# A change to a kernel

A Trainium2 kernel in raw Bass. Each change is traced through the code before it is run; then its result is given, and at the end why.

## The inputs

From the reference program:

~~~python
kernel_name = 'mk_gnn_resnorm_d1_gnn_r8_7ff9af'
~~~

The reference program's inputs, by name, type and shape:

~~~text
x: float32 [1250, 768]
src: int32 [40000]
dst: int32 [40000]
edge_type_3: int32 [40000]
L0_gnn_W1: float32 [3, 768, 768]
L0_gnn_q1: float32 [768, 4]
L0_gnn_k1: float32 [768, 4]
L0_gnn_b1: float32 [768]
L0_gnn_W2: float32 [3, 768, 768]
L0_gnn_q2: float32 [768, 1]
L0_gnn_k2: float32 [768, 1]
L0_gnn_b2: float32 [768]
~~~

## The kernel

This version passes the check below. Parts that the changes do not touch are left out, as marked.

~~~python
from contextlib import ExitStack
import concourse.bass as bass
from concourse import mybir
P = 128
F32 = mybir.dt.float32
F32R = mybir.dt.float32r
BF16 = mybir.dt.bfloat16
I32 = mybir.dt.int32
U32 = mybir.dt.uint32
U16 = mybir.dt.uint16
ALU = mybir.AluOpType
ACT = mybir.ActivationFunctionType
AX = mybir.AxisListType.X
SLOPE = 0.2
Z_EPS = 1e-16
LN_EPS = 1e-5
# ... lines 17 to 22 left out
def rgat(nc, x, src, dst, etype, W1, q1, k1, b1, W2, q2, k2, b2, out):
    N, F = x.shape
    E = src.shape[0]
    R = W1.shape[0]
    H = q1.shape[1]
    HD = F // H
    KT = F // P
    NT = (N + P - 1) // P
    NP = NT * P
    TAIL = N - (NT - 1) * P
    RS = R * NT
# ... lines 34 to 36 left out
    HF = F // 2
    EP = 125
    EC = E // EP
    NW = NP // WIN
    SW = NW // 2
    WM = RS * WIN
    RUNL = RUN * P
    NROW = E // GRAN
    PADL = RUNL
# ... lines 46 to 57 stand in the diff
        def sb(name, shape, dt=F32):
            return ctx.enter_context(nc.sbuf_tensor(name, shape, dt))
# ... lines 60 to 65 stand in the diff
        zm = sb("zm", [P, 512], BF16)
        i_m = sb("i_m", [P, WM], BF16)
        i_s = sb("i_s", [P, P], BF16)
# ... lines 69 to 74 left out
        qk2t = sb("qk2t", [P, NT, QC2])
        ks2 = sb("ks2", [P, NT, R])
# ... lines 77 to 82 left out
        b1b = sb("b1b", [P, F])
        b2b = sb("b2b", [P, F])
        code = sb("code", [P, EC])
        small = sb("small", [P, 64])
        smalli = sb("smalli", [P, 8], U32)
        ARENA = 22432
        ar = sb("arena", [P, ARENA])
        arena_at = nc.sbuf_base - ARENA * 4
        ps = [ctx.enter_context(nc.psum_tensor(f"ps{i}", [P, 512], F32)) for i in range(8)]
        def cut(at, n):
            assert at + n <= ARENA, (at, n)
            return ar[:, at:at + n]
        WS = KT * F
        wslot = [cut(i * WS, WS).rearrange("p (k f) -> p k f", k=KT) for i in range(2)]
        pos = [2 * WS]
        def take(n):
            pos[0] += n
            return cut(pos[0] - n, n)
# ... lines 101 to 119 left out
        pos[0] = 2 * WS
# ... lines 121 to 125 left out
        pos[0] = 0
        NX = 5
        e1 = [take(2 * DH).rearrange("p (h d) -> p h d", h=2) for _ in range(5)]
        e2 = [take(2 * DH).rearrange("p (h d) -> p h d", h=2) for _ in range(2)]
        xring = [take(XB) for _ in range(NX)]
        hst = take(DT * HF).rearrange("p (t f) -> p t f", t=DT)
        hmn = take(DT * HF).rearrange("p (t f) -> p t f", t=DT)
        abr_at = pos[0]
        abr = take(R * 4 * DH).rearrange("p (r c d) -> p r c d", r=R, c=4)
        def take_r(name, n):
# ... lines 136 to 185 stand in the diff
            v = Layer()
            v.H, v.qv, v.wqk, v.qk, v.ks, v.mk, v.mx, v.ab, v.C, v.abd, v.n = H, qv, wqk, qk, ks, mk, mx, ab, C, abd, n
            v.side = H if H > 1 else R
            return v
        L1 = layer(H, qv1, wqk1, qk1t, ks1, mk1, mx1, ab1, QC, ab_d, 0)
        L2 = layer(1, qv2, wqk2, qk2t, ks2, mk2, mx2, ab2, QC2, ab2_d, 1)
        L1.M, L1.cneg, L1.rows = Mk, cneg, Mk[0][:, 0, :]
        L2.M, L2.cneg, L2.rows = [Mk2, Mk2], cneg2, Mk2[:, 0, :]
        WOFF = [0, 3, 6]
# ... lines 195 to 202 stand in the diff
        PAIRS = NW // 2
        LOGITS_AT = R * KT + 2
        T_AT = LOGITS_AT + NT
# ... lines 206 to 210 left out
        XG = 4
        NB_X = 3 * KT
        def bank1(g, i):
# ... lines 214 to 229 stand in the diff
            return w_in[n % 2], 16 * (n // 2 + 1)
        def used(n):
            lay, r = n // 6, n % 3
            if n % 6 < 3:
                return S["wq_done"], (lay * R + r + 1) * KT
            return S["t_done"], (lay * R + r + 1) * NT
        block = ctx.enter_context(nc.Block())
        @block.sync
        def _(sp):
            for t, a in ((dsti, dst), (srci, src), (eti, etype)):
                sp.dma_start(t[0:EP, :], a.rearrange("(p c) -> p c", p=EP)).then_inc(S["edges_in"], 16)
            for q, k, t in ((q1, k1, qv1), (q2, k2, qv2)):
                h = t.shape[2] // 2
                sp.dma_start(t[:, :, 0:h], q.rearrange("(k p) h -> p k h", p=P), allow_slow_non_contiguous=True).then_inc(S["qv_in"], 16)
                sp.dma_start(t[:, :, h:2 * h], k.rearrange("(k p) h -> p k h", p=P), allow_slow_non_contiguous=True).then_inc(S["qv_in"], 16)
            sp.wait_ge(S["code_ready"], 1)
# ... lines 246 to 285 left out
            def load_ab1(g, r):
                hp, dh = group1(g)
                c = r * 8 + hp * 4
                sp.dma_start(abr[:, r, :, :], ab_d[c:c + 4, dh * DH:(dh + 1) * DH].partition_broadcast(P)).then_inc(ab_in[r], 16)
# ... lines 290 to 293 left out
            for g in range(NG1):
                hp, dh = group1(g)
                for r in range(R):
                    with sp.Fori(0, NT // NX) as j:
                        for i in range(NX):
                            sp.wait_ge(S["a_used"], j * NX + ((g * R + r) * NT + i + 1))
                            sp.dma_start(xring[i], xr_d[bass.ds(j * NX + (r * NT + i), 1), hp].squeeze(0)).then_inc(xr_in[i], 16)
                    sp.wait_ge(S["e_ready"], (g * R + r + 1) * NT)
                    if g + 1 < NG1:
                        load_ab1(g + 1, r)
# ... lines 304 to 355 stand in the diff
            pool.wait_ge(S["pool_ready"], 1)
            io = dict(allow_small_or_imprecise_dtypes=True)
            nc.gpsimd.affine_select(out=ident[:, :], in_=ident[:, :], compare_op=ALU.not_equal, fill=1.0,
                                    base=0, pattern=[[-1, P]], channel_multiplier=1).then_inc(S["consts"], 1)
            nc.gpsimd.iota(wrow, [[1, NW]], base=0, channel_multiplier=0, **io).then_inc(S["consts"], 1)
            nc.gpsimd.iota(small[:, 0:2], [[SW, 2]], base=0, channel_multiplier=1, **io).then_inc(S["consts"], 1)
            nc.gpsimd.memset(onesf[:, :], 1.0).then_inc(S["consts"], 1)
            nc.gpsimd.iota(wid, [[SW, 2], [0, RUN], [1, SW]], base=0, channel_multiplier=0, **io).then_inc(S["consts"], 1)
            nc.gpsimd.iota(i_m[:, :], [[1, WM]], base=0, channel_multiplier=0, **io).then_inc(S["consts"], 1)
            nc.gpsimd.iota(i_s[:, :], [[1, P]], base=0, channel_multiplier=0, **io).then_inc(S["consts"], 1)
            nc.gpsimd.memset(zm[:, :], 0.0).then_inc(S["consts"], 1)
            pool.wait_ge(S["code_out"], 32)
            pool.wait_ge(S["row_ready"], 1)
            for s in range(2):
                nc.gpsimd.indirect_dma_start(rowb[0:SW, s, :], None, code_d[0:E].rearrange("(p c) -> p c", c=EC),
                                             bass.IndirectOffsetOnAxis(smalli[0:SW, s:s + 1], 0)).then_inc(S["rows_in"], 16)
            pool.wait_ge(S["off_ready"], 1)
            pool.wait_ge(S["runs_out"], 16)
            for s in range(2):
                nc.gpsimd.indirect_dma_start(runb[0:SW, s, :], None, runs_d[:, :],
                                             bass.IndirectOffsetOnAxis(smalli[0:SW, 2 + s:3 + s], 0)).then_inc(S["runs_in"], 16)
            pool.wait_ge(S["wq_done"], R * KT)
            for s in range(2):
                nc.gpsimd.memset(stg1[s].rearrange("p a (h c) -> p a h c", h=2)[:, :, :, HD], 1.0).then_inc(S["ones_in"], 1)
            for g in range(NG1 - 1):
                pool.wait_ge(S["h_sum"], DT * (g + 1))
                nc.gpsimd.tensor_scalar(hmn, hst, 0.0, None, ALU.min).then_inc(S["h_lin"], 1)
                nc.gpsimd.tensor_scalar(hst, hst, 0.0, -1.0, ALU.max, ALU.add).then_inc(S["h_max"], 1)
                pool.wait_ge(S["h_max"], g + 1)
# ... lines 385 to 398 stand in the diff
            n = 0
            for t0 in range(0, NT, XG):
                for kt in range(KT):
                    w = min(XG, NT - t0) * P
                    act.wait_ge(S["x_tr"], n + 1)
                    nc.scalar.activation(xT[:, kt, t0 * P:t0 * P + w], ps[n % 2][:, 0:w], copy).then_inc(S["xt_ready"], 1)
                    n += 1
            def wq_out(lay, i):
                act.wait_ge(S["wq_done"], lay.n * R * KT + i + 1)
                r, kt = i // KT, i % KT
                o = lay.wqk[:, kt, :].rearrange("p (a r h) -> p a r h", a=2, r=R)[:, :, r, :]
                nc.scalar.activation(o, ps[6 + i % 2][:, 0:2 * lay.H].rearrange("p (a h) -> p a h", a=2), copy).then_inc(S["wq_ready"], 1)
# ... lines 411 to 474 left out
            for g in range(NG1):
                hp, dh = group1(g)
                for r in range(R):
                    act.wait_ge(ab_in[r], 16 * (g + 1))
                    for t in range(NT):
                        step = g * RS + r * NT + t
                        act.wait_ge(S["a_used"], step + 1)
                        act.wait_ge(S["e2_free"], step + 1)
# ... lines 483 to 486 left out
                        last.then_inc(S["e_ready"], 1)
                        if (r, t) == (0, 7) and g:
                            exp_min(g - 1)
                        if r == R - 1 and t in HT_OUT_AT and g:
                            ht_out(g - 1, HT_OUT_AT.index(t))
            def w2_upper(h, i):
                o = slice(i * WH // 2, (i + 1) * WH // 2)
                act.wait_ge(S["w2_in"], 16 * (h + 1))
                if h >= 2:
# ... lines 496 to 512 stand in the diff
                act.wait_ge(S["h_lin"], NG1 + c)
                nc.scalar.activation(hmn[:, :, c * P:(c + 1) * P], hmn[:, :, c * P:(c + 1) * P], ACT.Exp).then_inc(S["h_exp"], 1)
# ... lines 515 to 562 stand in the diff
            pe.wait_ge(S["consts"], 8)
            pe.wait_ge(S["ranks"], 1)
            for s in range(2):
                last = mm(ps[7][0:SW, s:s + 1], G[0:EP, s * SW:(s + 1) * SW], onesf[0:EP, 0:1], start=True, stop=True)
            last.then_inc(S["ranks"], 1)
            n = 0
            for t0 in range(0, NT, XG):
                if t0 == 0:
                    pe.wait_ge(S["x_in"], 16)
# ... lines 572 to 586 left out
            def wt_transposes(lay, i):
                r, kt = i // KT, i % KT
# ... lines 589 to 619 left out
            def transform_tile(r, t, kt):
                i = r * NT + t
                if kt == 0:
                    if t == 0:
                        pe.wait_ge(*landed(WOFF[1] + r))
                    if i >= 2:
                        pe.wait_ge(S["t_evac"], i - 1)
                    else:
                        pe.wait_ge(S["wt_ready"], R * KT)
                for b in range(2):
                    last = mm(ps[2 + 2 * (t % 2) + b][:, 0:HF], xT[:, kt, t * P:(t + 1) * P],
                              weights(WOFF[1] + r)[:, kt, b * HF:(b + 1) * HF], start=kt == 0, stop=kt == KT - 1)
                if kt == KT - 1:
                    last.then_inc(S["t_done"], 1)
            def transform(r, t0=0):
                for t in range(t0, NT):
                    for kt in range(KT):
                        transform_tile(r, t, kt)
            def unit(u):
                h = u // NT
# ... lines 640 to 650 stand in the diff
            mm(ps[7][0:1, 0:1], small[:, 8:9], onesf[:, 0:1], start=True, stop=True).then_inc(S["flag_tot"], 1)
            pe.sem_inc(S["c_done"], 2)
# ... lines 653 to 737 left out
            pe.sem_inc(S["a_used"], RING)
            pe.wait_ge(S["ab_rows"], 1)
            pe.wait_ge(S["wt_ready"], 2 * R * KT)
            for g in range(NG1):
# ... lines 742 to 747 left out
                def step(r, t):
# ... lines 749 to 765 left out
            pe.wait_ge(S["ht_ready"], 3 * NG1)
            for t in range(NT):
                logits(L2, t)
            for u in range(NU):
# ... lines 770 to 772 left out
                if u == AB2_AT:
                    ab_transposes(L2, 2 * R * KT)
# ... lines 775 to 796 stand in the diff
            links = [0]
            def link(ins):
                links[0] += 1
                ins.then_inc(S["chain"], 1)
                dve.wait_ge(S["chain"], links[0])
            V.memset(x_sb[:, NT - 1, :], 0.0).then_inc(S["x_zero"], 1)
            V.memset(f1[0:1, 0:PADL], float(2047 * CODE_DST)).then_inc(S["chain"], 1)
            links[0] += 1
            dve.wait_ge(S["edges_in"], 48)
            link(V.scalar_tensor_tensor(tmpf[0:EP, :], eti[0:EP, :], float(CODE_TYPE), srci[0:EP, :], ALU.mult, ALU.add))
            link(V.scalar_tensor_tensor(code[0:EP, :], dsti[0:EP, :], float(CODE_DST), tmpf[0:EP, :], ALU.mult, ALU.add))
            dve.sem_inc(S["code_ready"], 1)
            dve.wait_ge(S["consts"], 8)
            link(V.tensor_scalar(wrow, wrow, float(WIN * CODE_DST), None, ALU.mult))
            link(V.tensor_scalar(small[:, 2:4], small[:, 0:2], float(WIN * CODE_DST), None, ALU.mult))
            V.tensor_scalar(G[0:EP, :], wrow[0:EP, :], code[0:EP, 0:1], None, ALU.is_gt).then_inc(S["ranks"], 1)
            dve.wait_ge(S["ranks"], 2)
            link(V.tensor_scalar(small[0:SW, 4:6], ps[7][0:SW, 0:2], -1.0, 0.0, ALU.add, ALU.max))
            V.tensor_copy(smalli[0:SW, 0:2], small[0:SW, 4:6]).then_inc(S["row_ready"], 1)
# ... lines 816 to 882 left out
                dve.sem_inc(S["chain"], fb_links)
# ... lines 884 to 943 left out
            dve.sem_inc(S["e2_free"], 2)
            dve.wait_ge(S["bias_in"], 32)
            def attention1(g, r, t):
                hp, dh = group1(g)
                step = r * NT + (g * RS + t)
                dve.wait_ge(S["e_ready"], step + 1)
                V.tensor_tensor(e1[t % 5], e1[t % 5], e2[t % 2], ALU.max).then_inc(S["e2_free"], 1)
                dve.wait_ge(S["e2_free"], step + 3)
                cc = Ct[:, r * NT + t, dh * DH:(dh + 1) * DH].unsqueeze(1) if isinstance(r, int) else \
                    Ct[:, bass.ds(r * NT + t, 1), dh * DH:(dh + 1) * DH]
                V.scalar_tensor_tensor(e1[t % 5], e1[t % 5], 1.0, cc.broadcast_to([P, 2, DH]), ALU.min, ALU.mult).then_inc(S["a_ready"], 1)
# ... lines 955 to 970 left out
            for g in range(NG1):
# ... lines 972 to 975 left out
                with dve.Fori(1, R) as r:
                    for t in range(NT):
                        attention1(g, r, t)
            def w2_lower(h, i):
                o = slice(i * WH // 2, (i + 1) * WH // 2)
                dve.wait_ge(S["w2_hi_ready"], 2 * h + i + 1)
                V.tensor_tensor(w2_lo[h % 2][:, o], w2raw[:, o], w2_hi[h % 2][:, o], ALU.subtract).then_inc(S["w2_ready"], 1)
# ... lines 983 to 990 stand in the diff
            dve.wait_ge(S["h_sum"], DT * NG1)
            for c in range(3):
                o = slice(c * P, (c + 1) * P)
                V.tensor_scalar(hmn[:, :, o], hst[:, :, o], 0.0, None, ALU.min).then_inc(S["h_lin"], 1)
            for c in range(3):
                o = slice(c * P, (c + 1) * P)
                link(V.tensor_scalar(hst[:, :, o], hst[:, :, o], 0.0, -1.0, ALU.max, ALU.add))
# ... lines 998 to 1005 stand in the diff
                    dve.wait_ge(S["mk_step"], RS * H + i - 1)
                V.tensor_scalar(cneg2[i % 2], Ct[:, i, :], 0.0, -BIG, ALU.is_equal, ALU.mult).then_inc(S["mk_cneg"], 1)
            def maximum2(i):
# ... lines 1009 to 1011 left out
                if i + 1 < RS:
                    mask2(i + 1)
                dve.wait_ge(S["mk_cneg"], RS + i + 1)
                k = qk2t[:, t, R + r:R + r + 1]
                if t == 0:
                    last = V.tensor_scalar(Mk2[:, r, :], cneg2[i % 2], k, None, ALU.add)
                else:
                    dve.wait_ge(S["mk_step"], RS * H + i)
# ... lines 1020 to 1027 stand in the diff
                    maximum2(i)
                    i += 1
                if MK2_AT <= u < MK2_AT + NT // 2:
                    for t in range(2):
# ... lines 1032 to 1107 stand in the diff
    import numpy as _np
    import concourse.bacc as _bacc
    from concourse import mybir as _mybir
# ... lines 1111 to 1113 left out
    for name in _INS:
        a = _np.ascontiguousarray(inputs[name])
        arrays[f"in_{name}"] = a
        args.append(nc.dram_tensor(f"in_{name}", a.shape, _mybir.dt.from_np(a.dtype), kind="ExternalInput").ap())
# ... lines 1118 to 1121 left out
~~~

## The check

Each version is built for the chip and then run in the instruction-level simulator with its race detector on. The run must end, and the outputs must be finite and agree with the reference within bounds. A version can fail by a data race, a semaphore race, a deadlock, NaN or inf, wrong values, a read of memory that it has not written, or a refusal by the build. The simulator fills memory that was never written with NaN and refuses most reads of bytes that still belong to an earlier tile.

## Change 1, to the kernel above

~~~diff
--- before.py
+++ after.py
@@ -46,12 +46,18 @@
     XB = 2 * (HD + 1)
     DH = NP // 2
     DT = NT // 2
-    XW = F + 2
+    XW = 2 * F
+    NPART = 3
+    PART = -(-N // (2 * NPART)) * 2
+    PARTS = [(i * PART, min((i + 1) * PART, N)) for i in range(NPART)]
+    NSUB = -(-PART // P)
+    SUB = -(-PART // NSUB)
+    SUBS = [[(d, min(d + SUB, d1)) for d in range(d0, d1, SUB)] for d0, d1 in PARTS]
     assert EP * EC == E and R == 3 and H == 4 and WM * 2 <= 512 and NW <= 2 * P and HD * 2 == HF
     code_d = nc.dram_tensor("code_d", [E + PADL], F32).ap()
     runs_d = nc.dram_tensor("runs_d", [NROW, RUNL], F32).ap()
     xr_d = nc.dram_tensor("xr_d", [RS, 2, P, XB], F32).ap()
-    xr2_d = nc.dram_tensor("xr2_d", [RS, P, XW], F32).ap()
+    xr2_d = nc.dram_tensor("xr2_d", [RS, P, 2, F], F32).ap()
     ab_d = nc.dram_tensor("ab_d", [QC, NP], F32).ap()
     ab2_d = nc.dram_tensor("ab2_d", [QC2, NP], F32).ap()
     with ExitStack() as ctx:
@@ -60,6 +66,7 @@
         def sem(name):
             return ctx.enter_context(nc.semaphore(name))
         Ct = sb("Ct", [P, RS, NP], U16)
+        xT_at = nc.sbuf_base
         xT = sb("xT", [P, KT, NP])
         ident = sb("ident", [P, P])
         onesf = sb("onesf", [P, 2])
@@ -136,50 +143,56 @@
             pos[0] += -pos[0] % 8
             take(n)
             return nc.alloc_sbuf_tensor_at(name, [P, n], F32R, offset=arena_at + (pos[0] - n) * 4)
+        NXT = 3
         WH = KT * HF
         w2raw = cut(abr_at, WH)
         pos[0] = abr_at + WH
         w2_hi, w2_lo = [take_r("w2_hi0", WH)], [take_r("w2_lo0", WH)]
-        stg2_at = ARENA - 2 * (HF + 2)
-        assert pos[0] <= stg2_at
-        stg2 = [cut(stg2_at + i * (HF + 2), HF + 2) for i in range(2)]
+        stg2 = [take_r("stg2_0", XW // 2)]
+        assert pos[0] <= ARENA
         pos[0] = 0
         w2_hi.append(take_r("w2_hi1", WH))
         w2_lo.append(take_r("w2_lo1", WH))
-        xt_hi = [take_r(f"xt_hi{i}", F) for i in range(2)]
-        xt_lo = [take_r(f"xt_lo{i}", F) for i in range(2)]
+        xt_hi = [take_r(f"xt_hi{i}", F) for i in range(NXT)]
+        xt_lo = [take_r(f"xt_lo{i}", F) for i in range(NXT)]
         Mk2 = take(R * NP).rearrange("p (h d) -> p h d", h=R)
-        cneg2 = [take(NP // 2).bitcast(BF16) for _ in range(2)]
+        cneg2 = [take(NP // 2).bitcast(BF16), b1b[:, 0:NP // 2].bitcast(BF16)]
+        stg2.append(take_r("stg2_1", XW // 2))
+        stg2 = [s[:, :].rearrange("p (a f) -> p a f", a=2) for s in stg2]
         assert pos[0] <= abr_at
         pos[0] = 0
-        GT = 4
-        ost = take(GT * F).rearrange("p (t f) -> p t f", t=GT)
-        xres = take(GT * F).rearrange("p (t f) -> p t f", t=GT)
-        g1 = [take(512) for _ in range(2)]
-        g2 = [take(512) for _ in range(2)]
-        g_hi = [take_r(f"g_hi{i}", 512) for i in range(2)]
-        g_lo = [take_r(f"g_lo{i}", 512) for i in range(2)]
-        x_hi = [take_r(f"x_hi{i}", XW + XW % 8) for i in range(2)]
-        x_lo = [take_r(f"x_lo{i}", XW + XW % 8) for i in range(2)]
-        st6 = take(GT * 12).rearrange("p (t s) -> p t s", t=GT)
-        mv = take(GT * 2).rearrange("p (t s) -> p t s", t=GT)
+        xres = take(NSUB * F).rearrange("p (t f) -> p t f", t=NSUB)
+        oT = take(KT * PART).rearrange("p (k d) -> p k d", k=KT)
+        g1 = [take(PART) for _ in range(2)]
+        g2 = [take(PART) for _ in range(2)]
+        zacc = [take(PART) for _ in range(2)]
+        NG = 3
+        g_hi = [take_r(f"g_hi{i}", PART) for i in range(NG)]
+        g_lo = [take_r(f"g_lo{i}", PART) for i in range(NG)]
+        st6 = take(NSUB * 12).rearrange("p (t s) -> p t s", t=NSUB)
+        ost = take(NSUB * F).rearrange("p (t f) -> p t f", t=NSUB)
+        mv = small[:, 40:40 + NSUB * 2].rearrange("p (t s) -> p t s", t=NSUB)
         assert pos[0] <= abr_at
         pos[0] = abr_at
-        ab2r = take(R * 2 * 512).rearrange("p (r c d) -> p r c d", r=R, c=2)
-        x2ring = [take(XW) for _ in range(NX)]
-        assert pos[0] <= stg2_at
-        names = """edges_in x_in qv_in bias_in consts x_zero code_ready code_out runs_out ranks row_ready rows_in
+        ab2r = take(R * 2 * PART).rearrange("p (r c d) -> p r c d", r=R, c=2)
+        NXA = 2
+        x2ring = [take_r(f"x2a{i}", XW) for i in range(NXA)]
+        assert pos[0] <= abr_at + 3 * WH
+        x2ring += [nc.alloc_sbuf_tensor_at(f"x2b{i}", [P, XW], F32R, offset=xT_at + i * XW * 4) for i in range(KT * NP // XW)]
+        NX2 = len(x2ring)
+        names = """x2_hi_ready am_ready z_acc ot_act ot_dve o_tr edges_in x_in qv_in bias_in consts x_zero code_ready code_out runs_out ranks row_ready rows_in
         off_ready runs_in run_tr flag_sum flag_tot flag_ready x_tr xt_ready wt_tr wt_ready wq_done wq_ready
         qk_done qk_ready oh c_done c_ready fb_built fb_used fb_done fb_free fb_c fb_evac t_done t_evac
         ones_in mk_step mk_cneg mk_tr mk_red ab_ready ab_tr ab_rows ab_out e_ready e2_free a_ready a_used
         h_sum h_max o_sum h_lin h_exp h_ready h_tr ht_ready o_var o_std o_ready o_out chain pool_ready
-        x_hi_ready x2_free xb_ready o_norm x_rest w2_in w2_hi_ready w2_ready xt_hi_ready xt_lo_ready""".split()
+        xb_ready o_norm x_rest w2_in w2_hi_ready w2_ready xt_hi_ready xt_lo_ready""".split()
         S = {n: sem(n) for n in names}
         w_in = [sem(f"w_in{i}") for i in range(2)]
         xr_out = [sem(f"xr_out{i}") for i in range(2)]
         xr_in = [sem(f"xr_in{i}") for i in range(NX)]
         ab_in = [sem(f"ab_in{i}") for i in range(R)]
         xres_in = sem("xres_in")
+        x2_in = [sem(f"x2_in{i}") for i in range(NX2)]
         class Layer:
             pass
         def layer(H, qv, wqk, qk, ks, mk, mx, ab, C, abd, n):
@@ -195,8 +208,10 @@
         NU = 2 * RS
         W2_AT = [3, 5]
         MK2_AT, AB2_AT = 47, 54
-        GROUPS = [(0, 4), (4, 7), (7, 10)]
-        BASE = [0, 0, 6]
+        NB2 = 4
+        LAST = NPART - 1
+        OUT_AT = [2, 4, 6, 8]
+        STAT_AT = 10
         NG1 = 4
         NST = NG1 * RS
         RING = NX
@@ -214,16 +229,16 @@
             return ps[(DT * g + i) % 8]
         def ht_banks(g):
             return bank1(g + 1, DT), bank1(g + 1, DT + 1)
-        def bank2(g, i, b):
-            return ps[(BASE[g] + 2 * i + b) % 8]
+        def unit_bank(u):
+            return ps[2 + u % NB2]
+        def row_banks(g, i):
+            return ((ps[6], ps[7]), (ps[0], ps[1]), (ps[2], ps[3]), (ps[4], ps[5]))[i if g == LAST else 0]
         def group1(g):
             return g % 2, g // 2
-        def store_out(sp, g):
-            t0, t1 = GROUPS[g]
-            for t in range(t0, t1):
-                m = TAIL if t == NT - 1 else P
-                sp.wait_ge(S["o_ready"], t + 1)
-                sp.dma_start(out[t * P:t * P + m, :], ost[0:m, t - t0, :]).then_inc(S["o_out"], 16)
+        def store_out(sp, g, i):
+            d0, d1 = SUBS[g][i]
+            sp.wait_ge(S["o_ready"], g * NSUB + i + 1)
+            sp.dma_start(out[d0:d1, :], ost[0:d1 - d0, i, :]).then_inc(S["o_out"], 16)
         def weights(n):
             return wslot[n % 2]
         def landed(n):
@@ -304,52 +319,57 @@
                     elif r == 0:
                         load_w2(0)
             def load_ab2(g, r):
-                t0, t1 = GROUPS[g]
-                w = (t1 - t0) * P
-                sp.dma_start(ab2r[:, r, :, 0:w], ab2_d[r * 2:r * 2 + 2, t0 * P:t1 * P].partition_broadcast(P)).then_inc(ab_in[r], 16)
+                d0, d1 = PARTS[g]
+                sp.dma_start(ab2r[:, r, :, 0:d1 - d0], ab2_d[r * 2:r * 2 + 2, d0:d1].partition_broadcast(P)).then_inc(ab_in[r], 16)
+            def load_x2(i):
+                n = i % RS
+                if i < RS and n % NT == 0:
+                    for p in range(2):
+                        sp.wait_ge(xr_out[p], 16 * (RS // 2 + (n // NT + 1) * NT))
+                if i >= NX2:
+                    sp.wait_ge(S["a_used"], RING + NST + i - NX2 + 1)
+                sp.dma_start(x2ring[i % NX2][:, :].bitcast(F32).rearrange("p (a f) -> p a f", a=2), xr2_d[n]).then_inc(x2_in[i % NX2], 16)
             load_w2(1)
             for u in range(NU):
                 n, b = u // (2 * NT) * NT + u % NT, u // NT % 2
                 sp.wait_ge(S["t_evac"], RS + u + 1)
-                w = HF + 2 - 2 * b
-                sp.dma_start(xr2_d[n][:, b * (HF + 2):b * (HF + 2) + w], stg2[u % 2][:, 0:w]).then_inc(xr_out[u % 2], 16)
+                sp.dma_start(xr2_d[n][:, :, b * HF:(b + 1) * HF], stg2[u % 2].bitcast(F32)).then_inc(xr_out[u % 2], 16)
                 if u % NT == W2_AT[-1] + 1 and u // NT + 2 < 2 * R:
                     load_w2(u // NT + 2)
                 if u == AB2_AT + 1:
                     ab_store(L2)
                     for r in range(R):
                         load_ab2(0, r)
-                if u == NU - 4:
-                    for i in range(2):
-                        sp.wait_ge(xr_out[i], 16 * (RS // 2 + NT))
-                    for i in range(NX):
-                        sp.dma_start(x2ring[i], xr2_d[i]).then_inc(xr_in[i], 16)
-            def load_x(g):
-                for t in range(*GROUPS[g]):
-                    m = TAIL if t == NT - 1 else P
-                    sp.dma_start(xres[0:m, t - GROUPS[g][0], :], x[t * P:t * P + m, :]).then_inc(xres_in, 16)
-            for g, (t0, t1) in enumerate(GROUPS):
-                for r in range(R):
-                    if (g, r) == (0, 1):
-                        for i in range(2):
-                            sp.wait_ge(xr_out[i], 16 * (RS // 2 + NU // 2))
-                    with sp.Fori(1 if (g, r) == (0, 0) else 0, NT // NX) as j:
-                        for i in range(NX):
-                            sp.wait_ge(S["x2_free"], j * NX + ((g * R + r) * NT + i + 1))
-                            sp.dma_start(x2ring[i], xr2_d[bass.ds(j * NX + (r * NT + i), 1)].squeeze(0)).then_inc(xr_in[i], 16)
-                    if g + 1 < len(GROUPS):
-                        sp.wait_ge(S["e_ready"], NST + (g * R + r + 1) * NT)
-                        load_ab2(g + 1, r)
-                    if r == 0:
+                    for i in range(NXA):
+                        load_x2(i)
+            sp.wait_ge(S["xt_lo_ready"], NU)
+            for i in range(NXA, NX2):
+                load_x2(i)
+            def load_x(g, i):
+                d0, d1 = SUBS[g][i]
+                sp.dma_start(xres[0:d1 - d0, i, :], x[d0:d1, :]).then_inc(xres_in, 16)
+            for g in range(NPART):
+                for j in range(RS):
+                    if g * RS + j + NX2 < NPART * RS:
+                        load_x2(g * RS + j + NX2)
+                    if j == 12:
                         if g:
-                            sp.wait_ge(S["o_sum"], t0)
+                            sp.wait_ge(S["o_sum"], NSUB * g)
                         else:
                             sp.wait_ge(S["t_done"], RS + NU)
-                        load_x(g)
-                    if r == 1 and g:
-                        store_out(sp, g - 1)
-            store_out(sp, len(GROUPS) - 1)
-            sp.wait_ge(S["o_out"], 16 * NT)
+                        for i in range(NSUB):
+                            load_x(g, i)
+                    if j >= NT and j % NT == 0 and g < LAST:
+                        sp.wait_ge(S["e_ready"], NST + g * RS + j)
+                        load_ab2(g + 1, j // NT - 1)
+                    if j == 0 and g:
+                        sp.wait_ge(S["e_ready"], NST + g * RS)
+                        load_ab2(g, R - 1)
+                    if g and 22 <= j < 22 + NSUB:
+                        store_out(sp, g - 1, j - 22)
+            for i in range(NSUB):
+                store_out(sp, LAST, i)
+            sp.wait_ge(S["o_out"], 16 * NSUB * NPART)
         @block.gpsimd
         def _(pool):
             nc.gpsimd.memset(ident[:, :], 0.0).then_inc(S["pool_ready"], 1)
@@ -385,14 +405,22 @@
                 pool.wait_ge(S["h_exp"], g + 1)
                 nc.gpsimd.tensor_tensor(hst, hst, hmn, ALU.add).then_inc(S["h_ready"], 1)
             pool.wait_ge(S["h_tr"], 3 * NG1)
-            for s in range(2):
-                nc.gpsimd.memset(stg2[s][:, HF:HF + 2], 1.0).then_inc(S["ones_in"], 1)
             pool.wait_ge(S["bias_in"], 32)
-            for g, (t0, t1) in enumerate(GROUPS):
-                pool.wait_ge(xres_in, 16 * t1)
-                for t in range(t0, t1):
-                    m = TAIL if t == NT - 1 else P
-                    nc.gpsimd.tensor_tensor(xres[0:m, t - t0, :], xres[0:m, t - t0, :], b2b[0:m, :], ALU.add).then_inc(S["xb_ready"], 1)
+            for g, (d0, d1) in enumerate(PARTS):
+                z = zacc[g % 2][:, 0:d1 - d0]
+                for j in range(RS):
+                    n = g * RS + j
+                    pool.wait_ge(S["am_ready"], n + 1)
+                    if j == 0:
+                        nc.gpsimd.tensor_copy(z, g1[n % 2][:, 0:d1 - d0]).then_inc(S["z_acc"], 1)
+                    else:
+                        pool.wait_ge(S["z_acc"], n)
+                        nc.gpsimd.tensor_tensor(z, z, g1[n % 2][:, 0:d1 - d0], ALU.add).then_inc(S["z_acc"], 1)
+                    if j >= 18 and j % 2 == 0 and (j - 18) // 2 < NSUB:
+                        i = (j - 18) // 2
+                        k = SUBS[g][i][1] - SUBS[g][i][0]
+                        pool.wait_ge(xres_in, 16 * NSUB * (g + 1))
+                        nc.gpsimd.tensor_tensor(xres[0:k, i, :], xres[0:k, i, :], b2b[0:k, :], ALU.add).then_inc(S["xb_ready"], 1)
         @block.scalar
         def _(act):
             copy = ACT.Copy
@@ -496,17 +524,15 @@
                     act.wait_ge(S["t_done"], RS + (h - 1) * NT)
                 nc.scalar.activation(w2_hi[h % 2][:, o], w2raw[:, o], copy).then_inc(S["w2_hi_ready"], 1)
             def xt_upper(u):
-                if u >= 2:
-                    act.wait_ge(S["t_done"], RS + u - 1)
+                if u >= NXT:
+                    act.wait_ge(S["t_done"], RS + u - NXT + 1)
                 t = u % NT
-                nc.scalar.activation(xt_hi[u % 2][:, :].rearrange("p (k s) -> p k s", k=KT), xT[:, :, t * P:(t + 1) * P], copy).then_inc(S["xt_hi_ready"], 1)
+                nc.scalar.activation(xt_hi[u % NXT][:, :].rearrange("p (k s) -> p k s", k=KT), xT[:, :, t * P:(t + 1) * P], copy).then_inc(S["xt_hi_ready"], 1)
             def unit_out(u):
                 act.wait_ge(S["t_done"], RS + u + 1)
-                if u == 0:
-                    act.wait_ge(S["ones_in"], 4)
                 if u >= 2:
                     act.wait_ge(xr_out[u % 2], 16 * (RS // 2 + u // 2))
-                nc.scalar.activation(stg2[u % 2][:, 0:HF], ps[2 + u % 2][:, 0:HF], copy).then_inc(S["t_evac"], 1)
+                nc.scalar.activation(stg2[u % 2][:, 0, :], unit_bank(u)[:, 0:HF], copy).then_inc(S["x2_hi_ready"], 1)
             for i in range(2):
                 w2_upper(0, i)
             for c in range(3):
@@ -515,48 +541,56 @@
             for c in range(3):
                 ht_out(NG1 - 1, c)
             act.wait_ge(S["ht_ready"], 3 * NG1)
-            xt_upper(0)
-            xt_upper(1)
+            for u in range(NXT):
+                xt_upper(u)
             logits(L2)
-            for u in range(2, NU + 1):
-                if u < NU:
-                    xt_upper(u)
-                    if u % NT in W2_AT and u // NT + 1 < 2 * R:
-                        w2_upper(u // NT + 1, W2_AT.index(u % NT))
-                if u == 2:
-                    unit_out(0)
-                unit_out(u - 1)
-                if u == AB2_AT + 1:
+            for u in range(NU):
+                unit_out(u)
+                if u + NXT < NU:
+                    xt_upper(u + NXT)
+                if u % NT in W2_AT and u // NT + 1 < 2 * R:
+                    w2_upper(u // NT + 1, W2_AT.index(u % NT))
+                if u == AB2_AT:
                     ab_rows(L2)
+            def upper_out(g):
+                d0, d1 = PARTS[g]
+                act.wait_ge(S["a_used"], RING + NST + (g + 1) * RS)
+                if g:
+                    act.wait_ge(S["o_tr"], NSUB * g)
+                for k in range(0, KT, 2):
+                    nc.scalar.activation(oT[:, k, 0:d1 - d0], ps[k][:, 0:d1 - d0], copy).then_inc(S["ot_act"], 1)
             def deviations(g, i0, i1):
-                act.wait_ge(S["o_var"], GROUPS[g][0] + i1)
+                act.wait_ge(S["o_var"], g * NSUB + i1)
                 nc.scalar.activation(mv[:, i0:i1, 1], mv[:, i0:i1, 1], ACT.Sqrt).then_inc(S["o_std"], i1 - i0)
             def normalise(g, i):
-                t = GROUPS[g][0] + i
-                act.wait_ge(S["o_norm"], t + 1)
-                nc.scalar.activation(ost[:, i, :], ost[:, i, :], ACT.Identity, bias=mv[:, i, 0:1], scale=mv[:, i, 1:2]).then_inc(S["o_ready"], 1)
-            for g, (t0, t1) in enumerate(GROUPS):
-                w = (t1 - t0) * P
-                for r in range(R):
-                    act.wait_ge(ab_in[r], 16 * (NG1 + g + 1))
-                    for t in range(NT):
-                        step = NST + g * RS + r * NT + t
-                        act.wait_ge(S["e2_free"], step + 1)
-                        nc.scalar.activation(g1[t % 2][:, 0:w], ab2r[:, r, 0, 0:w], ACT.Exp, bias=qk2t[:, t, R + r:R + r + 1])
-                        nc.scalar.activation(g2[t % 2][:, 0:w], ab2r[:, r, 1, 0:w], ACT.Exp, bias=ks2[:, t, r:r + 1]).then_inc(S["e_ready"], 1)
-                        act.wait_ge(xr_in[t % NX], 16 * (step // NX + 1))
-                        act.wait_ge(S["a_used"], RING + step - 1)
-                        nc.scalar.activation(x_hi[t % 2][:, 0:XW], x2ring[t % NX], copy).then_inc(S["x_hi_ready"], 1)
-                        if (r, t) == (1, 0) and g:
-                            deviations(g - 1, 0, GROUPS[g - 1][1] - GROUPS[g - 1][0])
-                        if r == 1 and g and 0 <= t - 4 < GROUPS[g - 1][1] - GROUPS[g - 1][0]:
-                            normalise(g - 1, t - 4)
-            g, n = len(GROUPS) - 1, GROUPS[-1][1] - GROUPS[-1][0]
-            for i in range(n):
-                deviations(g, i, i + 1)
+                k = SUBS[g][i][1] - SUBS[g][i][0]
+                act.wait_ge(S["o_norm"], g * NSUB + i + 1)
+                nc.scalar.activation(ost[0:k, i, :], ost[0:k, i, :], ACT.Identity, bias=mv[0:k, i, 0:1], scale=mv[0:k, i, 1:2]).then_inc(S["o_ready"], 1)
+            for g, (d0, d1) in enumerate(PARTS):
+                w = d1 - d0
+                for j in range(RS):
+                    r, t = j // NT, j % NT
+                    n = g * RS + j
+                    if t == 0:
+                        act.wait_ge(ab_in[r], 16 * (NG1 + g + 1))
+                    if n >= 2:
+                        act.wait_ge(S["a_ready"], NST + n - 1)
+                        act.wait_ge(S["z_acc"], n - 1)
+                    nc.scalar.activation(g1[n % 2][:, 0:w], ab2r[:, r, 0, 0:w], ACT.Exp, bias=qk2t[:, t, R + r:R + r + 1])
+                    nc.scalar.activation(g2[n % 2][:, 0:w], ab2r[:, r, 1, 0:w], ACT.Exp, bias=ks2[:, t, r:r + 1]).then_inc(S["e_ready"], 1)
+                    if g:
+                        if j == 1:
+                            upper_out(g - 1)
+                        if j == STAT_AT + 2:
+                            deviations(g - 1, 0, NSUB)
+                        if STAT_AT + 4 <= j < STAT_AT + 4 + NSUB:
+                            normalise(g - 1, j - STAT_AT - 4)
+            upper_out(LAST)
+            for i in range(NSUB):
+                deviations(LAST, i, i + 1)
                 if i:
-                    normalise(g, i - 1)
-            normalise(g, n - 1)
+                    normalise(LAST, i - 1)
+            normalise(LAST, NSUB - 1)
         @block.tensor
         def _(pe):
             mm = nc.tensor.matmul
@@ -640,11 +674,11 @@
                 if u % NT == 0:
                     pe.wait_ge(S["w2_ready"], 2 * (h + 1))
                 pe.wait_ge(S["xt_lo_ready"], u + 1)
-                if u >= 2:
-                    pe.wait_ge(S["t_evac"], RS + u - 1)
+                if u >= NB2:
+                    pe.wait_ge(S["t_evac"], RS + u - NB2 + 1)
                 for kt in range(KT):
                     for n, (a, w) in enumerate(((xt_hi, w2_hi), (xt_hi, w2_lo), (xt_lo, w2_hi))):
-                        last = mm(ps[2 + u % 2][:, 0:HF], a[u % 2][:, kt * P:(kt + 1) * P], w[h % 2][:, kt * HF:(kt + 1) * HF],
+                        last = mm(unit_bank(u)[:, 0:HF], a[u % NXT][:, kt * P:(kt + 1) * P], w[h % 2][:, kt * HF:(kt + 1) * HF],
                                   start=kt == 0 and n == 0, stop=kt == KT - 1 and n == 2)
                 last.then_inc(S["t_done"], 1)
             pe.wait_ge(S["flag_sum"], 1)
@@ -775,22 +809,36 @@
                 unit(u)
             pe.wait_ge(S["ab_rows"], 2)
             pe.wait_ge(S["t_evac"], RS + NU)
-            for g, (t0, t1) in enumerate(GROUPS):
-                for i in range(t1 - t0):
-                    if g:
-                        pe.wait_ge(S["o_sum"], GROUPS[g - 1][0] + (i + 1 if g == 1 else max(i, 1)))
-                    for b in range(2):
-                        mm(bank2(g, i, b)[:, 0:HF + 2], zm[:, 0:P], zm[:, 0:HF + 2], start=True, stop=False, skip_group_check=True)
-                with pe.Fori(0, R) as r:
-                    for t in range(NT):
-                        pe.wait_ge(S["a_ready"], r * NT + (NST + g * RS + t + 1))
-                        for i in range(t1 - t0):
-                            for a, x_ in ((g_hi, x_hi), (g_hi, x_lo), (g_lo, x_hi)):
-                                for b in range(2):
-                                    n = HF + 2 - 2 * b
-                                    last = mm(bank2(g, i, b)[:, 0:n], a[t % 2][:, i * P:(i + 1) * P],
-                                              x_[t % 2][:, b * (HF + 2):b * (HF + 2) + n], start=False, stop=True, skip_group_check=True)
-                        last.then_inc(S["a_used"], 1)
+            def rows_out(g, i):
+                d0, d1 = SUBS[g][i]
+                c = d0 - PARTS[g][0]
+                a, b = row_banks(g, i)
+                pe.wait_ge(S["z_acc"], (g + 1) * RS)
+                pe.wait_ge(S["ot_act"], 3 * (g + 1))
+                pe.wait_ge(S["ot_dve"], 3 * (g + 1))
+                if i and g < LAST:
+                    pe.wait_ge(S["o_sum"], g * NSUB + i)
+                mm(a[0:d1 - d0, 400:401], zacc[g % 2][:, c:c + d1 - d0], onesf[:, 0:1], start=True, stop=True)
+                for k in range(KT):
+                    last = nc.tensor.transpose((a, b)[k // 3][0:d1 - d0, (k % 3) * P:(k % 3 + 1) * P], oT[:, k, c:c + d1 - d0], ident[:, :])
+                last.then_inc(S["o_tr"], 1)
+            for g, (d0, d1) in enumerate(PARTS):
+                w = d1 - d0
+                for j in range(RS):
+                    n = g * RS + j
+                    if g and j in OUT_AT:
+                        rows_out(g - 1, OUT_AT.index(j))
+                    pe.wait_ge(S["a_ready"], NST + n + 1)
+                    pe.wait_ge(x2_in[n % NX2], 16 * (n // NX2 + 1))
+                    hi, lo, xs = g_hi[n % NG][:, 0:w], g_lo[n % NG][:, 0:w], x2ring[n % NX2]
+                    for k in range(KT):
+                        if g and j == 0:
+                            pe.wait_ge(S["ot_dve" if k % 2 else "ot_act"], 3 * (g - 1) + k // 2 + 1)
+                        for m, (x_, a) in enumerate(((xs[:, k * P:(k + 1) * P], hi), (xs[:, k * P:(k + 1) * P], lo), (xs[:, F + k * P:F + (k + 1) * P], hi))):
+                            last = mm(ps[k][:, 0:w], x_, a, start=j == 0 and m == 0, stop=j == RS - 1 and m == 2)
+                    last.then_inc(S["a_used"], 1)
+            for i in range(NSUB):
+                rows_out(LAST, i)
         @block.vector
         def _(dve):
             V = nc.vector
@@ -983,8 +1031,13 @@
             def xt_lower(u):
                 t = u % NT
                 dve.wait_ge(S["xt_hi_ready"], u + 1)
-                V.tensor_tensor(xt_lo[u % 2][:, :].rearrange("p (k s) -> p k s", k=KT), xT[:, :, t * P:(t + 1) * P],
-                                xt_hi[u % 2][:, :].rearrange("p (k s) -> p k s", k=KT), ALU.subtract).then_inc(S["xt_lo_ready"], 1)
+                if u >= NXT:
+                    dve.wait_ge(S["t_done"], RS + u - NXT + 1)
+                V.tensor_tensor(xt_lo[u % NXT][:, :].rearrange("p (k s) -> p k s", k=KT), xT[:, :, t * P:(t + 1) * P],
+                                xt_hi[u % NXT][:, :].rearrange("p (k s) -> p k s", k=KT), ALU.subtract).then_inc(S["xt_lo_ready"], 1)
+            def x2_lower(u):
+                dve.wait_ge(S["x2_hi_ready"], u + 1)
+                V.tensor_tensor(stg2[u % 2][:, 1, :], unit_bank(u)[:, 0:HF], stg2[u % 2][:, 0, :], ALU.subtract).then_inc(S["t_evac"], 1)
             for i in range(2):
                 w2_lower(0, i)
             rows1(NG1 - 1)
@@ -998,8 +1051,8 @@
                 dve.wait_ge(S["h_exp"], NG1 + c)
                 V.tensor_tensor(hst[:, :, o], hst[:, :, o], hmn[:, :, o], ALU.add).then_inc(S["h_ready"], 1)
             dve.wait_ge(S["h_tr"], 3 * NG1)
-            xt_lower(0)
-            xt_lower(1)
+            for u in range(NXT):
+                xt_lower(u)
             dve.wait_ge(S["qk_ready"], 2)
             def mask2(i):
                 if i >= 2:
@@ -1020,8 +1073,10 @@
                     last = V.scalar_tensor_tensor(Mk2[:, r, 0:N], cneg2[i % 2][:, 0:N], k, Mk2[:, r, 0:N], ALU.add, ALU.max)
                 last.then_inc(S["mk_step"], 1)
             i = 0
-            for u in range(2, NU):
-                xt_lower(u)
+            for u in range(NU):
+                x2_lower(u)
+                if u + NXT < NU:
+                    xt_lower(u + NXT)
                 if u % NT in W2_AT and u // NT + 1 < 2 * R:
                     w2_lower(u // NT + 1, W2_AT.index(u % NT))
                 if u % 3 and i < RS:
@@ -1032,76 +1087,73 @@
                         reduce(L2, 0, 2 * (u - MK2_AT) + t)
                 if u == MK2_AT + NT // 2:
                     shifts(L2)
-            def attention2(g, r, t):
-                t0, t1 = GROUPS[g]
-                w = (t1 - t0) * P
-                step = r * NT + (NST + g * RS + t)
-                dve.wait_ge(S["e_ready"], step + 1)
-                v = g1[t % 2][:, 0:w]
-                link(V.tensor_tensor(v, v, g2[t % 2][:, 0:w], ALU.max))
-                cc = Ct[:, r * NT + t, t0 * P:t1 * P]
-                link(V.scalar_tensor_tensor(v, v, 1.0, cc, ALU.min, ALU.mult))
-                dve.wait_ge(S["a_used"], RING + step - 1)
-                hi, lo = g_hi[t % 2][:, 0:w], g_lo[t % 2][:, 0:w]
-                V.tensor_copy(hi, v).then_inc(S["chain"], 1)
-                links[0] += 1
-                dve.wait_ge(S["x_hi_ready"], step - NST + 1)
-                V.tensor_tensor(x_lo[t % 2][:, 0:XW], x2ring[t % NX], x_hi[t % 2][:, 0:XW], ALU.subtract).then_inc(S["x2_free"], 1)
-                dve.wait_ge(S["chain"], links[0])
-                V.tensor_tensor(lo, v, hi, ALU.subtract).then_inc(S["e2_free"], 1)
-                dve.wait_ge(S["e2_free"], step + 3)
-                dve.sem_inc(S["a_ready"], 1)
-            z2 = small[:, 16:16 + GT]
-            def rows2(g):
-                t0, t1 = GROUPS[g]
+            def attention2(g, j):
+                d0, d1 = PARTS[g]
+                w, n = d1 - d0, g * RS + j
+                dve.wait_ge(S["e_ready"], NST + n + 1)
+                v = g1[n % 2][:, 0:w]
+                link(V.tensor_tensor(v, v, g2[n % 2][:, 0:w], ALU.max))
+                V.scalar_tensor_tensor(v, v, 1.0, Ct[:, j, d0:d1], ALU.min, ALU.mult).then_inc(S["am_ready"], 1)
+                dve.wait_ge(S["am_ready"], n + 1)
+                if n >= NG:
+                    dve.wait_ge(S["a_used"], RING + NST + n - NG + 1)
+                hi, lo = g_hi[n % NG][:, 0:w], g_lo[n % NG][:, 0:w]
+                link(V.tensor_copy(hi, v))
+                V.tensor_tensor(lo, v, hi, ALU.subtract).then_inc(S["a_ready"], 1)
+            z2 = small[:, 16:16 + NSUB]
+            def upper_out(g):
+                d0, d1 = PARTS[g]
                 dve.wait_ge(S["a_used"], RING + NST + (g + 1) * RS)
                 if g:
-                    dve.wait_ge(S["o_out"], 16 * t0)
-                for i in range(t1 - t0):
-                    last = V.tensor_scalar(z2[:, i:i + 1], bank2(g, i, 0)[:, HF:HF + 1], Z_EPS, None, ALU.add)
+                    dve.wait_ge(S["o_tr"], NSUB * g)
+                for k in range(1, KT, 2):
+                    V.tensor_copy(oT[:, k, 0:d1 - d0], ps[k][:, 0:d1 - d0]).then_inc(S["ot_dve"], 1)
+            def rows2(g, i):
+                k = SUBS[g][i][1] - SUBS[g][i][0]
+                banks = row_banks(g, i)
+                dve.wait_ge(S["o_tr"], g * NSUB + i + 1)
+                if g:
+                    dve.wait_ge(S["o_out"], 16 * ((g - 1) * NSUB + i + 1))
+                link(V.tensor_scalar(z2[0:k, i:i + 1], banks[0][0:k, 400:401], Z_EPS, None, ALU.add))
+                link(V.reciprocal(z2[0:k, i:i + 1], z2[0:k, i:i + 1]))
+                dve.wait_ge(S["xb_ready"], g * NSUB + i + 1)
+                for b in range(2):
+                    last = V.scalar_tensor_tensor(ost[0:k, i, b * HF:(b + 1) * HF], banks[b][0:k, 0:HF], z2[0:k, i:i + 1],
+                                                  xres[0:k, i, b * HF:(b + 1) * HF], ALU.mult, ALU.add)
+                last.then_inc(S["o_sum"], 1)
+            def statistics(g, i):
+                k = SUBS[g][i][1] - SUBS[g][i][0]
+                dve.wait_ge(S["o_sum"], g * NSUB + i + 1)
+                for b in range(2):
+                    last = V.bn_stats(st6[0:k, i, b * 6:(b + 1) * 6], ost[0:k, i, b * HF:(b + 1) * HF])
                 link(last)
-                link(V.reciprocal(z2[:, 0:t1 - t0], z2[:, 0:t1 - t0]))
-                for i in range(t1 - t0):
-                    k = TAIL if t0 + i == NT - 1 else P
-                    dve.wait_ge(S["xb_ready"], t0 + i + 1)
-                    for b in range(2):
-                        last = V.scalar_tensor_tensor(ost[0:k, i, b * HF:(b + 1) * HF], bank2(g, i, b)[0:k, 0:HF], z2[0:k, i:i + 1],
-                                                      xres[0:k, i, b * HF:(b + 1) * HF], ALU.mult, ALU.add)
-                    last.then_inc(S["o_sum"], 1)
-                    if g == len(GROUPS) - 1:
-                        statistics(g, i, i + 1)
-                        if i:
-                            scales(g, i - 1, i)
-            def statistics(g, i0, i1):
-                dve.wait_ge(S["o_sum"], GROUPS[g][0] + i1)
-                for i in range(i0, i1):
-                    for b in range(2):
-                        last = V.bn_stats(st6[:, i, b * 6:(b + 1) * 6], ost[:, i, b * HF:(b + 1) * HF])
-                link(last)
-                for i in range(i0, i1):
-                    last = V.bn_aggr(mv[:, i, :], st6[:, i, :])
-                link(last)
-                V.tensor_scalar(mv[:, i0:i1, 1], mv[:, i0:i1, 1], LN_EPS, None, ALU.add).then_inc(S["o_var"], i1 - i0)
+                link(V.bn_aggr(mv[0:k, i, :], st6[0:k, i, :]))
+                V.tensor_scalar(mv[0:k, i, 1:2], mv[0:k, i, 1:2], LN_EPS, None, ALU.add).then_inc(S["o_var"], 1)
             def scales(g, i0, i1):
-                dve.wait_ge(S["o_std"], GROUPS[g][0] + i1)
+                dve.wait_ge(S["o_std"], g * NSUB + i1)
                 link(V.reciprocal(mv[:, i0:i1, 1], mv[:, i0:i1, 1]))
                 V.scalar_tensor_tensor(mv[:, i0:i1, 0], mv[:, i0:i1, 0], -1.0, mv[:, i0:i1, 1], ALU.mult, ALU.mult).then_inc(S["o_norm"], i1 - i0)
-            dve.sem_inc(S["x2_free"], NX)
-            for g in range(len(GROUPS)):
-                for t in range(NT):
-                    if t == 2 and g:
-                        rows2(g - 1)
-                    attention2(g, 0, t)
-                    if t == 6 and g:
-                        statistics(g - 1, 0, GROUPS[g - 1][1] - GROUPS[g - 1][0])
-                for t in range(NT):
-                    attention2(g, 1, t)
-                    if t == 2 and g:
-                        scales(g - 1, 0, GROUPS[g - 1][1] - GROUPS[g - 1][0])
-                for t in range(NT):
-                    attention2(g, 2, t)
-            rows2(len(GROUPS) - 1)
-            scales(len(GROUPS) - 1, GROUPS[-1][1] - GROUPS[-1][0] - 1, GROUPS[-1][1] - GROUPS[-1][0])
+            V.memset(mv[:, :, :], 1.0).then_inc(S["chain"], 1)
+            links[0] += 1
+            dve.wait_ge(S["chain"], links[0])
+            for g in range(NPART):
+                for j in range(RS):
+                    attention2(g, j)
+                    if g:
+                        if j == 1:
+                            upper_out(g - 1)
+                        if j - 1 in OUT_AT:
+                            rows2(g - 1, OUT_AT.index(j - 1))
+                            statistics(g - 1, OUT_AT.index(j - 1))
+                        if j == STAT_AT + 3:
+                            scales(g - 1, 0, NSUB)
+            upper_out(LAST)
+            for i in range(NSUB):
+                rows2(LAST, i)
+                statistics(LAST, i)
+                if i:
+                    scales(LAST, i - 1, i)
+            scales(LAST, NSUB - 1, NSUB)
 _INS = ["x", "src", "dst", "edge_type_3", "L0_gnn_W1", "L0_gnn_q1", "L0_gnn_k1", "L0_gnn_b1",
         "L0_gnn_W2", "L0_gnn_q2", "L0_gnn_k2", "L0_gnn_b2"]
 def kernel(**inputs):
~~~

### Trace

Step 1. The hunks, in order.
- Sizes: XW = 2F, with NPART, PART, SUB and SUBS added; xr2_d becomes [RS, P, 2, F].
- xT_at records the base before xT.
- Arena: three xt_hi/xt_lo, stg2 as f32r hi/lo pairs, cneg2[1] on b1b, and oT, zacc, three g_hi/g_lo, mv in small, x2ring over arena and xT. Semaphores x2_in, z_acc, ot_act, ot_dve, o_tr, am_ready and x2_hi_ready are added.
- Banks: unit_bank is ps[2..5]; row_banks is ps6/7, then ps0..5 in the last part.
- SP: load_x2, new store_out, new ab2 reload points, o_out.
- Pool: accumulates zacc and adds b2b.
- ACT: unit_out, upper_out, deviations, normalise.
- PE: four unit banks, rows_out, transposed aggregation.
- DVE: x2_lower, attention2, rows2, statistics, scales.

Step 2. Shapes. HF = 2·HD and H = 4, and (a, b)[k // 3] covers KT = 6, so F = 768 and HF = 384. GROUPS ended at 10, so NT = 10, NP = 1280, RS = 30, NU = 60, NST = 120. N lies in 1153..1280. For N = 1250, PART = 418, NSUB = 4 and SUB = 105. No width exceeds 428, so each accumulator fits one bank, and column 400 clears the three 128-column transposes.

Step 3. Arena. abr_at = 6400 + 2560 + 1930 + 1920 + 1920 = 14730. w2raw ends at 17034, w2_hi0 is 17040..19344, w2_lo0 ends at 21648, and stg2_0 ends at 22416, which is ≤ 22432 (16 words spare). The low part is 4608, then 9216 after the xt tiles, Mk2 to 13056, cneg2 to 13696, stg2_1 to 14464, below 14730. The last phase is 3072, oT 5580, g1 6416, g2 7252, zacc 8088, g tiles 10626, st6 10674, ost 13746: fits. ab2r ends at 17238, and x2a is 17240..20312, below 21642. xT holds 7680 words, exactly five x2b slots, so NX2 = 7.

Step 4. Do new tiles overwrite live ones? ab2r and x2a lie over w2raw, w2_hi0 and w2_lo0. SP loads them at u = 55 after t_evac ≥ RS+56; the even weight slot was last read by unit 49, and w2raw by w2_lower at u = 45. x2b lies over xT, and `sp.wait_ge(S["xt_lo_ready"], NU)` follows the last read. g1 lies over xt_hi, and ACT has passed t_done RS+60. g_lo lies over Mk2, which also holds the ab rows; DVE reaches it after e_ready, which follows ab_in, whose load follows ab_store. The inner waits of ab_store are not printed.

Step 5. Unit pipeline. u = 0: PE waits xt_lo_ready 1, ACT waits t_done 31 and writes hi, DVE waits x2_hi_ready 1 and writes lo with one PSUM input, and t_evac becomes 31. u = 4 returns to ps2 and waits t_evac RS+1, which is unit 0. Slot reuse of stg2 waits xr_out 16·(15+u//2), so each parity has one DMA in flight. xt slot 0 at u = 3 waits t_done RS+1 on both writers. The maxima finish by u = 44, before MK2_AT = 47. The mk and logits banks are in lines left out.

Step 6. x2 ring. load_x2(0) waits xr_out 16·25, load 10 waits 16·35, load 20 waits 16·45: ten stores of each parity per relation. Load 7 waits a_used 126, so step 0 has released slot 0. PE waits x2_in[n % 7] ≥ 16·(n//7+1), with one load in flight per semaphore. The f32 bitcasts preserve values already written as f32r; whether the builder accepts a DMA as producer of an f32r operand, the Trainium skill does not say.

Step 7. Attention. n = 0: ACT writes g1/g2, DVE takes the max, links, multiplies and raises am_ready; hi is linked before lo. n = 2: ACT waits a_ready 121 and z_acc 1, which frees g1[0] from DVE and Pool. n = 3: g_hi[0] waits a_used 126, which is step 0. n = 89: a_used 212, step 86. Pool's sum waits z_acc ≥ n. zacc[0] is reused at n = 60 after am_ready 61, and DVE passed o_tr for part 0 long before that.

Step 8. PSUM turnover. At g = 1, j = 0, PE waits per bank on ot_act or ot_dve (1, 2, 3) before start=True. ACT and DVE copy different banks. rows_out(0, i) waits for o_sum when i > 0. rows_out(1, 0) has no o_sum wait; is rows2(0, 3) still reading ps6? ot_dve ≥ 6 comes from later instructions on the FIFO DVE queue, after statistics waited o_sum 4, so that closes. In the last part, rows_out(2, 1) uses ps0/1 after all six copies.

Step 9. Progress. SP at j = 12 of g = 1 waits o_sum 4, reached at DVE j = 9. Pool needs xres_in at j = 18. ACT at j = 12 needs o_var 4, from DVE j = 9. Stores at j = 22 need o_ready from ACT j = 14..17. No cycle appears.

Step 10. ost reuse. SP issues store_out(0, 0..3) at g = 1, j = 22..25, and each does `.then_inc(S["o_out"], 16)`. Between them SP waits only on o_ready and a_used, never on o_out. DVE at g = 2, j = 3 runs rows2(1, 0) with `dve.wait_ge(S["o_out"], 16 * ((g - 1) * NSUB + i + 1))`, which is 16. All four stores may have been issued by then: PE's early steps of g = 2 need x2 loads that SP queues around them. So can 16 be reached without store 0? The Trainium skill's DMA page states that with two DMAs in flight on one semaphore, a wait for 16·(k+1) can pass early through the later DMA's engine increments, and that completion is not FIFO per issuing engine. Eight increments from store 0 and eight from store 1 meet it.

Step 11. Does another line close step 10? The removed rows2 waited `16 * t0`, the total of all stores issued so far. The new waits are 16, 32, 48, 64, of which only 64 is a total. The last part repeats it with 80, 96, 112. No printed DVE or SP wait on `o_out` sits between. Slots x2_in, xr_out and ab_in are split per buffer; o_out is not. xres_in is waited at its full total, 64·(g+1), so it is sound.

Step 12. Remaining. mv is memset to 1 before the partial-row statistics, so the full-partition Sqrt and reciprocal read written data. small columns 16..19 and 40..47 do not meet the printed uses. oT reuse waits o_tr 4g.

Step 13. Weighing. Space, bank turnover, ring counts and progress close. The fault left is the partial-total wait on o_out, a semaphore race by construction that would also admit a data race on ost. It should be reported as the wait itself. The doubt is whether the detector treats stores on one queue as ordered; f32r producer acceptance is a lesser risk.

Verdict before the run: it fails with a semaphore race (chance of passing: 38 in 100).

### Result

The version failed with a semaphore race.

~~~text
SemaphoreRace: DVE (I-13026) waits for semaphore $167 o_out >= 16, which can be met by SP (I-1217) (incremented it to 16) and also by SP (I-1229) (incremented it to 64): on hardware the wait may pass after either.
~~~

## Trying a fix

Step 10 found it: $167 is `o_out`, I-13026 is the wait of `rows2(1, 0)` for 16, and I-1217 and I-1229 are part 0's first and fourth stores. A repair can give each `ost` slot its own counter, which also mends waits 32, 48 and 80 to 112.

~~~diff
--- before.py
+++ after.py
@@ -185,5 +185,5 @@
         qk_done qk_ready oh c_done c_ready fb_built fb_used fb_done fb_free fb_c fb_evac t_done t_evac
         ones_in mk_step mk_cneg mk_tr mk_red ab_ready ab_tr ab_rows ab_out e_ready e2_free a_ready a_used
-        h_sum h_max o_sum h_lin h_exp h_ready h_tr ht_ready o_var o_std o_ready o_out chain pool_ready
+        h_sum h_max o_sum h_lin h_exp h_ready h_tr ht_ready o_var o_std o_ready chain pool_ready
         xb_ready o_norm x_rest w2_in w2_hi_ready w2_ready xt_hi_ready xt_lo_ready""".split()
         S = {n: sem(n) for n in names}
@@ -194,4 +194,5 @@
         xres_in = sem("xres_in")
         x2_in = [sem(f"x2_in{i}") for i in range(NX2)]
+        o_out = [sem(f"o_out{i}") for i in range(NSUB)]
         class Layer:
             pass
@@ -239,5 +240,5 @@
             d0, d1 = SUBS[g][i]
             sp.wait_ge(S["o_ready"], g * NSUB + i + 1)
-            sp.dma_start(out[d0:d1, :], ost[0:d1 - d0, i, :]).then_inc(S["o_out"], 16)
+            sp.dma_start(out[d0:d1, :], ost[0:d1 - d0, i, :]).then_inc(o_out[i], 16)
         def weights(n):
             return wslot[n % 2]
@@ -370,5 +371,6 @@
             for i in range(NSUB):
                 store_out(sp, LAST, i)
-            sp.wait_ge(S["o_out"], 16 * NSUB * NPART)
+            for i in range(NSUB):
+                sp.wait_ge(o_out[i], 16 * NPART)
         @block.gpsimd
         def _(pool):
@@ -1114,5 +1116,5 @@
                 dve.wait_ge(S["o_tr"], g * NSUB + i + 1)
                 if g:
-                    dve.wait_ge(S["o_out"], 16 * ((g - 1) * NSUB + i + 1))
+                    dve.wait_ge(o_out[i], 16 * g)
                 link(V.tensor_scalar(z2[0:k, i:i + 1], banks[0][0:k, 400:401], Z_EPS, None, ALU.add))
                 link(V.reciprocal(z2[0:k, i:i + 1], z2[0:k, i:i + 1]))
~~~

Slot i of part g is stored only after `o_ready`, which follows `rows2(g, i)` and its wait for `16 * g`. Each counter therefore has one store in flight, and every wait is a full total. The last waits ask 48 of each. No SBUF is added; NSUB - 1 more semaphores are needed. A left-out use of the old name or a second fault hidden behind this race is the remaining risk, and neither seems likely. Chance of passing: 80 in 100.

The patched version passed the check.

The run confirms that the wait for `16 * g` on `o_out[i]` ends the race on that counter; the patched version was not run on a chip. The patch cures the fault: each `ost` slot has its own counter, with one store in flight. It keeps all four stores overlapping and gives up only NSUB - 1 semaphores. One counter per slot is not the only possible repair: a wait in `rows2` for `16 * NSUB * g`, the total of the earlier parts' stores, would be sound too, but each slot would then wait for all four stores. No other printed wait needs the same mending.

## Why change 1 failed

The deciding rule is on the Trainium skill's DMA page: the engines of a DMA finish separately, so DMAs in flight on one semaphore can fill each other's count, and only the full total proves that all have landed. Before the change, `rows2` waited `16 * t0`, the total of every store of the earlier groups.

A chip is exposed too: in the last part, `rows2(2, 0)` could overwrite `ost[:, 0]` while part 1's first store still reads it, corrupting output rows. Actual corruption was not run.

The trace in hindsight. The forecast before the first run was right. Steps 10 and 11 decided it, and both hold. The arena sums, the ring counts, a_used 212 and the stop at `u` = 44 recount correctly. Step 2's N = 1250 is the size of x in the input list; the message's 64 agrees with four stores per part. The mk and logits banks and the inner waits of `ab_store` rested on left-out lines. The patched version's pass settles, for the check only, the doubt over f32r tiles filled by DMA, and the message settles that the detector does not treat the increments of these stores of one queue on `o_out` as ordered for this wait. The patched version's run showed no second fault.

To carry over. When a change makes a consumer wait for some of the DMAs on a semaphore instead of for all of them, look at each increment that the wait does not count. It is safe if it is ordered after the wait, or after the increments that the wait counts. Where neither holds, wait for the total, or give each slice its own semaphore with one DMA in flight.
